# A change to a kernel

A Trainium2 kernel in raw Bass. Each change is traced through the code before it is run; then its result is given, and at the end why.

## The kernel

This version passes the check below.

~~~python
import concourse.bass as bass
from concourse import mybir
from contextlib import ExitStack
def adaln_moe_ffn_kernel(nc, x, cond, w0, b0, w1, b1, w2, b2, mix_w, mix_b, w_base, gate_w, lora_a, lora_b, out):
    f32, f32r = mybir.dt.float32, mybir.dt.float32r
    ALU = mybir.AluOpType
    ACT = mybir.ActivationFunctionType
    AX = mybir.AxisListType
    P = 128
    BATCH, CH, D = x.shape
    K = mix_w.shape[0]
    E, R, _ = lora_a.shape
    ER = E * R
    GA = ER + E
    SPT = P // CH
    TILES = BATCH // SPT
    C = D // P
    SLOTS = 4
    GROUPS = TILES // SLOTS
    QUAD = 32
    PARTS = P // QUAD
    HALF = D // 2
    WIDE = D + GA
    LOW = -3.0e38
    PER_ROUND = 8
    ROUNDS = CH // PER_ROUND
    x_tiles = x.rearrange("(t s) c d -> t (s c) d", s=SPT)
    out_tiles = out.rearrange("(t s) c d -> t (s c) d", s=SPT)
    ctx = ExitStack()
    with ctx:
        def sb(name, shape, dt=f32):
            return ctx.enter_context(nc.sbuf_tensor(name, shape, dt))
        def sem(name):
            return ctx.enter_context(nc.semaphore(name))
        ident = sb("ident", [P, P])
        ones = sb("ones", [P, P])
        ones_r = sb("ones_r", [P, P], f32r)
        cond_sb = sb("cond_sb", [P, P])
        condT = sb("condT", [P, P])
        w0_sb = sb("w0_sb", [P, P])
        w1_sb = sb("w1_sb", [P, P])
        w2_sb = sb("w2_sb", [P, K])
        b0_col = sb("b0_col", [P, 1])
        b1_col = sb("b1_col", [P, 1])
        b2_row = sb("b2_row", [1, K])
        h1T = sb("h1T", [P, P])
        h2T = sb("h2T", [P, P])
        att_max = sb("att_max", [P, 1])
        att_neg = sb("att_neg", [P, 1])
        att_exp = sb("att_exp", [P, K])
        att_sum = sb("att_sum", [P, 1])
        att_inv = sb("att_inv", [P, 1])
        att = sb("att", [P, K])
        att_parts = sb("att_parts", [P, PARTS, QUAD])
        attT = sb("attT", [P, BATCH], f32r)
        mix_raw = sb("mix_raw", [P, CH + 1, CH])
        mix_parts = sb("mix_parts", [P, CH + 1, CH])
        mix_reps = sb("mix_reps", [P, CH + 1, SPT, CH], f32r)
        warm = sb("warm", [P, 1])
        agg_bd = sb("agg_bd", [P, TILES, SPT, CH])
        agg_b = sb("agg_b", [P, TILES])
        w_nat = sb("w_nat", [P, C, D])
        wT_hi = sb("wT_hi", [P, C, WIDE], f32r)
        wT_lo = sb("wT_lo", [P, C, WIDE], f32r)
        ga_nat = sb("ga_nat", [GA, D])
        b_nat = sb("b_nat", [P, C, ER])
        b_twice = sb("b_twice", [P, C, 2, ER])
        bT_hi = sb("bT_hi", [P, D], f32r)
        bT_lo = sb("bT_lo", [P, D], f32r)
        w_sum = sb("w_sum", [P, D])
        ga_sum = sb("ga_sum", [P, GA])
        x_sb = sb("x_sb", [P, SLOTS, D])
        xb = sb("xb", [P, SLOTS, D])
        xb_part = sb("xb_part", [P, 2, D])
        y_hi = sb("y_hi", [P, 2, C, P], f32r)
        y_lo = sb("y_lo", [P, 2, C, P], f32r)
        ga = sb("ga", [P, GA + 6])
        top8 = sb("top8", [P, 8])
        taken = sb("taken", [P, 8])
        rest = sb("rest", [P, E + 6])
        chosen = sb("chosen", [P, E])
        gap = sb("gap", [P, 2, E])
        gap_exp = sb("gap_exp", [P, 2, E])
        gate = sb("gate", [P, E])
        gate_total = sb("gate_total", [P, 1])
        gate_inv = sb("gate_inv", [P, 1])
        hs = sb("hs", [P, ER])
        hs_parts = sb("hs_parts", [P, 2, 2, ER])
        hsT = sb("hsT", [P, 2, P], f32r)
        o_sb = sb("o_sb", [P, SLOTS, D])
        ps = ctx.enter_context(nc.psum_tensor("ps", [P, 8, 512], f32))
        YT, HT, OA, OB = 0, 2, 4, 6
        ident_ready, ones_ready = sem("ident_ready"), sem("ones_ready")
        raw_zeroed, bd_zeroed, warm_ready = sem("raw_zeroed"), sem("bd_zeroed"), sem("warm_ready")
        fill_step = sem("fill_step")
        cond_in, w0_in, w1_in, w2_in = sem("cond_in"), sem("w0_in"), sem("w1_in"), sem("w2_in")
        b0_in, b1_in, b2_in = sem("b0_in"), sem("b1_in"), sem("b2_in")
        mix_in, ga_in, b_in = sem("mix_in"), sem("ga_in"), sem("b_in")
        w_in = [sem(f"w_in{a}") for a in range(C)]
        mix_hi_ready, mix_parted, mix_ready = sem("mix_hi_ready"), sem("mix_parted"), sem("mix_ready")
        condT_ps, condT_ready = sem("condT_ps"), sem("condT_ready")
        h_ps, h_ready = sem("h_ps"), sem("h_ready")
        logits_ps, att_step, att_exp_ready = sem("logits_ps"), sem("att_step"), sem("att_exp_ready")
        att_ready, attT_ps, attT_ready = sem("att_ready"), sem("attT_ps"), sem("attT_ready")
        wT_ps, w_hi_ready, w_lo_ready = sem("wT_ps"), sem("w_hi_ready"), sem("w_lo_ready")
        gaT_ps, ga_hi_ready, ga_lo_ready = sem("gaT_ps"), sem("ga_hi_ready"), sem("ga_lo_ready")
        b_copied, bT_ps, b_hi_ready, b_lo_ready = sem("b_copied"), sem("bT_ps"), sem("b_hi_ready"), sem("b_lo_ready")
        agg_ps, agg_ready, aggb_ready = sem("agg_ps"), sem("agg_ready"), sem("aggb_ready")
        aggb_ps = sem("aggb_ps")
        wsum_ps, wsum_ready, gasum_ps, gasum_ready = sem("wsum_ps"), sem("wsum_ready"), sem("gasum_ps"), sem("gasum_ready")
        x_in = [sem(f"x_in{k}") for k in range(SLOTS)]
        stored = [sem(f"stored{k}") for k in range(SLOTS)]
        mixed = sem("mixed")
        yhi_ready, ylo_ready = sem("yhi_ready"), sem("ylo_ready")
        ga_done = sem("ga_done")
        gate_step = sem("gate_step")
        gap_ready, gap_exp_ready = sem("gap_ready"), sem("gap_exp_ready")
        hs_ready, hsT_ps, hsT_ready = sem("hs_ready"), sem("hsT_ps"), sem("hsT_ready")
        lora_done, half_ready, out_ready = sem("lora_done"), sem("half_ready"), sem("out_ready")
        xb_step, xb_ready = sem("xb_step"), sem("xb_ready")
        hs_step = sem("hs_step")
        LINKS = 8
        block = ctx.enter_context(nc.Block())
        @block.sync
        def _(sp):
            sp.dma_start(cond_sb[:], cond).then_inc(cond_in, 16)
            sp.dma_start(w0_sb[:], w0).then_inc(w0_in, 16)
            sp.dma_start(w1_sb[:], w1).then_inc(w1_in, 16)
            sp.wait_ge(raw_zeroed, 1)
            for q in range(PARTS):
                rows = slice(q * QUAD, q * QUAD + K)
                sp.dma_start(mix_raw[rows, 0:CH, :], mix_w.rearrange("k o i a -> k o (i a)")).then_inc(mix_in, 16)
                sp.dma_start(mix_raw[rows, CH, :], mix_b).then_inc(mix_in, 16)
            sp.dma_start(w2_sb[:], w2).then_inc(w2_in, 16)
            for a in range(C):
                sp.dma_start(w_nat[:, a], w_base[a * P:(a + 1) * P, :]).then_inc(w_in[a], 16)
            for k in range(SLOTS):
                sp.dma_start(x_sb[:, k], x_tiles[k]).then_inc(x_in[k], 16)
            def step(t, k, first, last, turn):
                if not first:
                    sp.wait_ge(out_ready, t)
                    sp.dma_start(out_tiles[t - 1], o_sb[:, (k - 1) % SLOTS]).then_inc(stored[(k - 1) % SLOTS], 16)
                if not turn:
                    sp.wait_ge(mixed, t + 1)
                    sp.wait_ge(xb_ready, t + 1)
                    sp.dma_start(x_sb[:, k], x_tiles[t + SLOTS]).then_inc(x_in[k], 16)
            for k in range(SLOTS):
                step(k, k, k == 0, False, False)
            with sp.Fori(1, GROUPS - 1) as g:
                for k in range(SLOTS):
                    step(g * SLOTS + k, k, False, False, False)
            for k in range(SLOTS):
                step((GROUPS - 1) * SLOTS + k, k, False, k == SLOTS - 1, True)
            sp.wait_ge(out_ready, TILES)
            sp.dma_start(out_tiles[TILES - 1], o_sb[:, SLOTS - 1]).then_inc(stored[SLOTS - 1], 16)
            for k in range(SLOTS):
                sp.wait_ge(stored[k], 16 * GROUPS)
        @block.gpsimd
        def _(pool):
            nc.gpsimd.memset(ident[:], 0.0).then_inc(fill_step, 1)
            pool.dma_start(b0_col[:], b0.rearrange("(p a) -> p a", a=1)).then_inc(b0_in, 16)
            pool.wait_ge(fill_step, 1)
            nc.gpsimd.affine_select(out=ident[:], in_=ident[:], compare_op=ALU.not_equal, fill=1.0, base=0,
                                    pattern=[[-1, P]], channel_multiplier=1).then_inc(ident_ready, 1)
            pool.dma_start(b1_col[:], b1.rearrange("(p a) -> p a", a=1)).then_inc(b1_in, 16)
            pool.dma_start(b2_row[:], b2.rearrange("(a k) -> a k", a=1)).then_inc(b2_in, 16)
            nc.gpsimd.memset(ones[:], 1.0).then_inc(ones_ready, 1)
            nc.gpsimd.memset(att_parts[:], 0.0).then_inc(ones_ready, 1)
            nc.gpsimd.memset(ones_r[:].bitcast(f32), 1.0).then_inc(ones_ready, 1)
            pool.dma_start(ga_nat[0:ER, :], lora_a.rearrange("e r d -> (e r) d")).then_inc(ga_in, 16)
            pool.dma_start(ga_nat[ER:GA, :], gate_w).then_inc(ga_in, 16)
            half = TILES // 2
            nc.gpsimd.memset(agg_bd[:, half:TILES], 0.0).then_inc(bd_zeroed, 1)
            for a in range(C):
                pool.dma_start(b_nat[:, a].rearrange("p (e r) -> p e r", e=E),
                               lora_b.rearrange("e (a p) r -> a p e r", p=P)[a]).then_inc(b_in, 16)
            nc.gpsimd.memset(ga[:], LOW).then_inc(ones_ready, 1)
            nc.gpsimd.memset(taken[:], LOW).then_inc(ones_ready, 1)
            pool.wait_ge(b_in, 16 * C)
            nc.gpsimd.tensor_copy(b_twice[:, :, 0], b_nat[:]).then_inc(b_copied, 1)
            nc.gpsimd.tensor_copy(b_twice[:, :, 1], b_nat[:]).then_inc(b_copied, 1)
            pool.wait_ge(wsum_ready, 1)
            pool.wait_ge(aggb_ready, SPT)
            def step(t, k, turn, peeled):
                pool.wait_ge(x_in[k], 16 * turn + 16)
                nc.gpsimd.tensor_tensor(xb_part[:, k % 2], w_sum[:],
                                        agg_b[:, bass.ds(t, 1)].to_broadcast([P, D]), ALU.mult).then_inc(xb_step, 1)
                pool.wait_ge(xb_step, t + 1)
                if not peeled:
                    pool.wait_ge(out_ready, t - SLOTS + 1)
                nc.gpsimd.tensor_tensor(xb[:, k], xb_part[:, k % 2], x_sb[:, k], ALU.add).then_inc(xb_ready, 1)
            for k in range(SLOTS):
                step(k, k, 0, True)
            with pool.Fori(1, GROUPS) as g:
                for k in range(SLOTS):
                    step(g * SLOTS + k, k, g, False)
        @block.scalar
        def _(act):
            act.wait_ge(warm_ready, 1)
            nc.scalar.activation(warm[:], warm[:], ACT.Gelu)
            def w_hi(a):
                act.wait_ge(wT_ps, a + 1)
                nc.scalar.activation(wT_hi[:, :, a * P:(a + 1) * P], ps[:, 2 + a % 2, :].rearrange("p (c n) -> p c n", c=C),
                                     ACT.Copy).then_inc(w_hi_ready, 1)
            def agg(r):
                bank = 4 + 2 * (r % 2)
                act.wait_ge(agg_ps, r + 1)
                for s in range(SPT):
                    rows = slice(s * CH, (s + 1) * CH)
                    src = ps[rows, bank:bank + 2, :].rearrange("p a n -> p (a n)") \
                        .rearrange("p (o t s) -> p s t o", s=SPT, t=TILES)[:, s]
                    nc.scalar.copy(agg_bd[rows, :, s, r * PER_ROUND:(r + 1) * PER_ROUND], src).then_inc(agg_ready, 1)
            act.wait_ge(h_ps, 1)
            act.wait_ge(b0_in, 16)
            nc.scalar.activation(h1T[:], ps[:, 0, P:2 * P], ACT.Gelu, bias=b0_col[:]).then_inc(h_ready, 1)
            act.wait_ge(h_ps, 2)
            act.wait_ge(b1_in, 16)
            nc.scalar.activation(h2T[:], ps[:, 0, 2 * P:3 * P], ACT.Gelu, bias=b1_col[:]).then_inc(h_ready, 1)
            act.wait_ge(att_step, 2)
            nc.scalar.activation(att_exp[:], ps[:, 0, 3 * P:3 * P + K], ACT.Exp, bias=att_neg[:],
                                 accum_out=att_sum[:]).then_inc(att_exp_ready, 1)
            w_hi(0)
            w_hi(1)
            act.wait_ge(gaT_ps, 1)
            nc.scalar.activation(wT_hi[:, :, D:WIDE], ps[:, 1, 0:C * GA].rearrange("p (c n) -> p c n", c=C),
                                 ACT.Copy).then_inc(ga_hi_ready, 1)
            act.wait_ge(bd_zeroed, 2)
            agg(0)
            w_hi(2)
            agg(1)
            w_hi(3)
            agg(2)
            agg(3)
            act.wait_ge(bT_ps, 1)
            nc.scalar.activation(bT_hi[:], ps[:, 2, :], ACT.Copy).then_inc(b_hi_ready, 1)
            act.wait_ge(gasum_ps, 1)
            nc.scalar.activation(ga_sum[:], ps[:, 3, 0:GA], ACT.Copy).then_inc(gasum_ready, 1)
            def yhi(t, k):
                act.wait_ge(mixed, t + 1)
                nc.scalar.activation(y_hi[:, k % 2], ps[:, YT + k % 2, :].rearrange("p (c n) -> p c n", c=C),
                                     ACT.Copy).then_inc(yhi_ready, 1)
            def copy_hsT(t, k):
                act.wait_ge(hsT_ps, t + 1)
                nc.scalar.activation(hsT[:, k % 2], ps[:, HT, 0:P], ACT.Copy, scale=2.0).then_inc(hsT_ready, 1)
            yhi(0, 0)
            yhi(1, 1)
            act.wait_ge(wsum_ps, 1)
            nc.scalar.activation(w_sum[:], ps[:, 3, :], ACT.Copy).then_inc(wsum_ready, 1)
            def step(t, k, first, last):
                if not first:
                    copy_hsT(t - 1, (k - 1) % SLOTS)
                act.wait_ge(gap_ready, t + 1)
                nc.scalar.activation(gap_exp[:, k % 2], gap[:, k % 2], ACT.Exp).then_inc(gap_exp_ready, 1)
                if not last:
                    yhi(t + 2, k)
            for k in range(SLOTS):
                step(k, k, k == 0, False)
            with act.Fori(1, GROUPS - 1) as g:
                for k in range(SLOTS):
                    step(g * SLOTS + k, k, False, False)
            for k in range(SLOTS):
                step((GROUPS - 1) * SLOTS + k, k, False, k >= SLOTS - 2)
            copy_hsT(TILES - 1, SLOTS - 1)
        @block.vector
        def _(dve):
            nc.vector.memset(warm[:], 0.0).then_inc(warm_ready, 1)
            nc.vector.memset(mix_raw[:], 0.0).then_inc(raw_zeroed, 1)
            half = TILES // 2
            nc.vector.memset(agg_bd[:, 0:half // 2], 0.0)
            dve.wait_ge(condT_ps, 1)
            nc.vector.tensor_copy(condT[:], ps[:, 0, 0:P]).then_inc(condT_ready, 1)
            nc.vector.memset(agg_bd[:, half // 2:half], 0.0).then_inc(bd_zeroed, 1)
            def w_lo(a):
                dve.wait_ge(w_hi_ready, a + 1)
                cols = slice(a * P, (a + 1) * P)
                nc.vector.tensor_tensor(wT_lo[:, :, cols], ps[:, 2 + a % 2, :].rearrange("p (c n) -> p c n", c=C),
                                        wT_hi[:, :, cols].bitcast(f32), ALU.subtract).then_inc(w_lo_ready, 1)
            dve.wait_ge(mix_in, 16 * 2 * PARTS)
            nc.vector.tensor_copy(mix_parts[:].bitcast(f32r), mix_raw[:]).then_inc(mix_hi_ready, 1)
            dve.wait_ge(mix_hi_ready, 1)
            los = slice(P // 2, P)
            nc.vector.tensor_tensor(mix_parts[los], mix_raw[los], mix_parts[los], ALU.subtract).then_inc(mix_parted, 1)
            dve.wait_ge(logits_ps, 1)
            nc.vector.reduce_max(att_max[:], ps[:, 0, 3 * P:3 * P + K], AX.X).then_inc(att_step, 1)
            dve.wait_ge(att_step, 1)
            nc.vector.tensor_scalar(att_neg[:], att_max[:], -1.0, None, ALU.mult).then_inc(att_step, 1)
            dve.wait_ge(mix_parted, 1)
            reps = mix_parts[:].rearrange("p (o a) i -> p o a i", a=1).to_broadcast([P, CH + 1, SPT, CH])
            nc.vector.tensor_copy(mix_reps[:, 0:CH // 2], reps[:, 0:CH // 2]).then_inc(mix_ready, 1)
            dve.wait_ge(att_exp_ready, 1)
            nc.vector.reciprocal(att_inv[:], att_sum[:]).then_inc(att_step, 1)
            dve.wait_ge(att_step, 3)
            nc.vector.tensor_scalar(att[:], att_exp[:], att_inv[:], None, ALU.mult).then_inc(att_step, 1)
            dve.wait_ge(att_step, 4)
            dve.wait_ge(ones_ready, 2)
            pairs = att_parts[:].rearrange("p (a h) n -> p a h n", h=2)
            twice = att[:].rearrange("p (a n) -> p a n", a=1).to_broadcast([P, 2, K])
            nc.vector.tensor_copy(pairs[:, :, 0, 0:K].bitcast(f32r), twice).then_inc(att_step, 1)
            dve.wait_ge(att_step, 5)
            nc.vector.tensor_tensor(pairs[:, :, 1, 0:K], twice, pairs[:, :, 0, 0:K], ALU.subtract).then_inc(att_ready, 1)
            dve.wait_ge(attT_ps, 1)
            nc.vector.tensor_copy(attT[:], ps[:, 0, 0:BATCH]).then_inc(attT_ready, 1)
            nc.vector.tensor_copy(mix_reps[:, CH // 2:CH + 1], reps[:, CH // 2:CH + 1]).then_inc(mix_ready, 1)
            w_lo(0)
            w_lo(1)
            dve.wait_ge(ga_hi_ready, 1)
            nc.vector.tensor_tensor(wT_lo[:, :, D:WIDE], ps[:, 1, 0:C * GA].rearrange("p (c n) -> p c n", c=C),
                                    wT_hi[:, :, D:WIDE].bitcast(f32), ALU.subtract).then_inc(ga_lo_ready, 1)
            w_lo(2)
            w_lo(3)
            dve.wait_ge(aggb_ps, 1)
            for s in range(SPT):
                rows = slice(s * CH, (s + 1) * CH)
                nc.vector.tensor_copy(agg_b[rows, :], ps[rows, 0, 256:256 + BATCH]
                                      .rearrange("p (t s) -> p s t", s=SPT)[:, s]).then_inc(aggb_ready, 1)
            dve.wait_ge(b_hi_ready, 1)
            nc.vector.tensor_tensor(bT_lo[:], ps[:, 2, :], bT_hi[:].bitcast(f32), ALU.subtract).then_inc(b_lo_ready, 1)
            dve.wait_ge(gasum_ready, 1)
            dve.wait_ge(ones_ready, 5)
            dve.wait_ge(aggb_ready, SPT)
            def ylo(t, k):
                dve.wait_ge(yhi_ready, t + 1)
                nc.vector.tensor_tensor(y_lo[:, k % 2], ps[:, YT + k % 2, :].rearrange("p (c n) -> p c n", c=C),
                                        y_hi[:, k % 2].bitcast(f32), ALU.subtract).then_inc(ylo_ready, 1)
            def link(ins, t, n):
                ins.then_inc(gate_step, 1)
                dve.wait_ge(gate_step, LINKS * t + n)
            def choose(t, k):
                bank, gp = OB + k % 2, k % 2
                scalar = agg_b[:, bass.ds(t, 1)]
                dve.wait_ge(ga_done, t + 1)
                link(nc.vector.scalar_tensor_tensor(
                    out=ga[:, ER:GA], in0=ga_sum[:, ER:GA], scalar=scalar,
                    in1=ps[:, bank, HALF + ER:HALF + GA], op0=ALU.mult, op1=ALU.add), t, 1)
                nc.vector.scalar_tensor_tensor(
                    out=ga[:, 0:ER], in0=ga_sum[:, 0:ER], scalar=scalar,
                    in1=ps[:, bank, HALF:HALF + ER], op0=ALU.mult, op1=ALU.add).then_inc(gate_step, 1)
                link(nc.vector.max(top8[:], ga[:, ER:GA]), t, 3)
                link(nc.vector.tensor_copy(taken[:, 0:2], top8[:, 0:2]), t, 4)
                nc.vector.tensor_scalar(gap[:, gp], ga[:, ER:GA], top8[:, 0:1], None, ALU.subtract).then_inc(gap_ready, 1)
                link(nc.vector.match_replace(rest[:], taken[:], ga[:, ER:GA + 6], LOW), t, 5)
                nc.vector.tensor_tensor(chosen[:], rest[:, 0:E], ga[:, ER:GA], ALU.not_equal).then_inc(gate_step, 1)
            def scale(t, k):
                gp = k % 2
                dve.wait_ge(gate_step, LINKS * t + 6)
                dve.wait_ge(gap_exp_ready, t + 1)
                link(nc.vector.scalar_tensor_tensor(out=gate[:], in0=gap_exp[:, gp], scalar=1.0, in1=chosen[:],
                                                    op0=ALU.mult, op1=ALU.mult, accum_out=gate_total[:]), t, 7)
                link(nc.vector.reciprocal(gate_inv[:], gate_total[:]), t, 8)
                nc.vector.scalar_tensor_tensor(
                    out=hs[:].rearrange("p (e r) -> p e r", e=E), in0=ga[:, 0:ER].rearrange("p (e r) -> p e r", e=E),
                    scalar=gate_inv[:], in1=gate[:].rearrange("p (e a) -> p e a", a=1).to_broadcast([P, E, R]),
                    op0=ALU.mult, op1=ALU.mult).then_inc(hs_step, 1)
                dve.wait_ge(hs_step, 2 * t + 1)
                nc.vector.tensor_copy(hs_parts[:, gp, 0].bitcast(f32r), hs[:]).then_inc(hs_step, 1)
                dve.wait_ge(hs_step, 2 * t + 2)
                nc.vector.tensor_tensor(hs_parts[:, gp, 1], hs[:], hs_parts[:, gp, 0], ALU.subtract).then_inc(hs_ready, 1)
            def finish(t, k, turn, peeled):
                dve.wait_ge(lora_done, t + 1)
                dve.wait_ge(xb_ready, t + 1)
                if not peeled:
                    dve.wait_ge(stored[k], 16 * turn)
                nc.vector.tensor_tensor(o_sb[:, k, HALF:D], ps[:, OB + k % 2, 0:HALF], xb[:, k, HALF:D],
                                        ALU.add).then_inc(half_ready, 1)
                nc.vector.tensor_tensor(o_sb[:, k, 0:HALF], ps[:, OA + k % 2, 0:HALF], xb[:, k, 0:HALF],
                                        ALU.add).then_inc(out_ready, 1)
            ylo(0, 0)
            ylo(1, 1)
            def step(t, k, turn, first, last, peeled):
                choose(t, k)
                if not first:
                    back = 1 if k == 0 else 0
                    finish(t - 1, (k - 1) % SLOTS, turn - back, peeled)
                scale(t, k)
                if not last:
                    ylo(t + 2, k)
            for k in range(SLOTS):
                step(k, k, 0, k == 0, False, True)
            for k in range(SLOTS):
                step(SLOTS + k, k, 1, False, False, k == 0)
            with dve.Fori(2, GROUPS - 1) as g:
                for k in range(SLOTS):
                    step(g * SLOTS + k, k, g, False, False, False)
            for k in range(SLOTS):
                step((GROUPS - 1) * SLOTS + k, k, GROUPS - 1, False, k >= SLOTS - 2, False)
            finish(TILES - 1, SLOTS - 1, GROUPS - 1, False)
        @block.tensor
        def _(pe):
            def turn_w(a):
                pe.wait_ge(w_in[a], 16)
                if a >= 2:
                    pe.wait_ge(w_lo_ready, a - 1)
                for c in range(C):
                    last = nc.tensor.transpose(ps[:, 2 + a % 2, c * P:(c + 1) * P], w_nat[:, a, c * P:(c + 1) * P],
                                               ident[:])
                last.then_inc(wT_ps, 1)
            pe.wait_ge(ident_ready, 1)
            pe.wait_ge(cond_in, 16)
            nc.tensor.transpose(ps[:, 0, 0:P], cond_sb[:], ident[:]).then_inc(condT_ps, 1)
            pe.wait_ge(condT_ready, 1)
            pe.wait_ge(w0_in, 16)
            nc.tensor.matmul(ps[:, 0, P:2 * P], w0_sb[:], condT[:], start=True, stop=True).then_inc(h_ps, 1)
            pe.wait_ge(h_ready, 1)
            pe.wait_ge(w1_in, 16)
            nc.tensor.matmul(ps[:, 0, 2 * P:3 * P], w1_sb[:], h1T[:], start=True, stop=True).then_inc(h_ps, 1)
            pe.wait_ge(h_ready, 2)
            pe.wait_ge(w2_in, 16)
            pe.wait_ge(b2_in, 16)
            pe.wait_ge(ones_ready, 1)
            nc.tensor.matmul(ps[:, 0, 3 * P:3 * P + K], h2T[:], w2_sb[:], start=True, stop=False)
            nc.tensor.matmul(ps[:, 0, 3 * P:3 * P + K], ones[0:1, :], b2_row[:], start=False, stop=True).then_inc(logits_ps, 1)
            turn_w(0)
            turn_w(1)
            pe.wait_ge(att_ready, 1)
            nc.tensor.transpose(ps[:, 0, 0:BATCH], att_parts[:].rearrange("p a n -> p (a n)"), ident[:]).then_inc(attT_ps, 1)
            pe.wait_ge(ga_in, 32)
            for c in range(C):
                last = nc.tensor.transpose(ps[:, 1, c * GA:(c + 1) * GA], ga_nat[:, c * P:(c + 1) * P],
                                           ident[0:GA, 0:GA])
            last.then_inc(gaT_ps, 1)
            pe.wait_ge(attT_ready, 1)
            def kernels(o):
                return mix_reps[:, o].rearrange("p s i -> p (s i)")
            def agg(r):
                bank = 4 + 2 * (r % 2)
                if r >= 2:
                    pe.wait_ge(agg_ready, SPT * (r - 1))
                for n in range(PER_ROUND):
                    at = (n % (PER_ROUND // 2)) * BATCH
                    last = nc.tensor.matmul(ps[:, bank + n // (PER_ROUND // 2), at:at + BATCH],
                                            kernels(r * PER_ROUND + n), attT[:], start=True, stop=True)
                last.then_inc(agg_ps, 1)
            pe.wait_ge(mix_ready, 1)
            agg(0)
            agg(1)
            turn_w(2)
            pe.wait_ge(mix_ready, 2)
            agg(2)
            turn_w(3)
            agg(3)
            nc.tensor.matmul(ps[:, 0, 256:256 + BATCH], kernels(CH), attT[:], start=True, stop=True).then_inc(aggb_ps, 1)
            pe.wait_ge(b_copied, 2)
            pe.wait_ge(w_lo_ready, C)
            for a in range(C):
                last = nc.tensor.transpose(ps[:, 2, a * P:(a + 1) * P], b_twice[:, a].rearrange("p h n -> p (h n)"), ident[:])
            last.then_inc(bT_ps, 1)
            pe.wait_ge(ga_lo_ready, 1)
            for c in range(C):
                nc.tensor.matmul(ps[:, 3, 0:GA], ones_r[:], wT_hi[:, c, D:WIDE], start=(c == 0), stop=False)
                last = nc.tensor.matmul(ps[:, 3, 0:GA], ones_r[:], wT_lo[:, c, D:WIDE], start=False, stop=(c == C - 1))
            last.then_inc(gasum_ps, 1)
            def mix(t, k, turn):
                pe.wait_ge(x_in[k], 16 * turn + 16)
                rhs = agg_bd[:].rearrange("p t s o -> p t (s o)")[:, bass.ds(t, 1), :].rearrange("p t n -> p (t n)")
                for c in range(C):
                    last = nc.tensor.matmul(ps[:, YT + k % 2, c * P:(c + 1) * P], x_sb[:, k, c * P:(c + 1) * P],
                                            rhs, start=True, stop=True)
                last.then_inc(mixed, 1)
            def base(t, k, out, cols):
                for c in range(C):
                    hi, lo = y_hi[:, k % 2, c], y_lo[:, k % 2, c]
                    nc.tensor.matmul(out, hi, wT_hi[:, c, cols], start=(c == 0), stop=False)
                    nc.tensor.matmul(out, hi, wT_lo[:, c, cols], start=False, stop=False)
                    last = nc.tensor.matmul(out, lo, wT_hi[:, c, cols], start=False, stop=(c == C - 1))
                return last
            def lora(t, k):
                pe.wait_ge(hsT_ready, t + 1)
                for bank, cols in ((OB, slice(HALF, D)), (OA, slice(0, HALF))):
                    out = ps[:, bank + k % 2, 0:HALF]
                    nc.tensor.matmul(out, hsT[:, k % 2], bT_hi[:, cols], start=False, stop=False, skip_group_check=True)
                    last = nc.tensor.matmul(out, hsT[:, k % 2], bT_lo[:, cols], start=False, stop=True,
                                            skip_group_check=True)
                last.then_inc(lora_done, 1)
            def turn_hs(t, k):
                pe.wait_ge(hs_ready, t + 1)
                nc.tensor.transpose(ps[:, HT, 0:P], hs_parts[:, k % 2].rearrange("p h n -> p (h n)"),
                                    ident[:]).then_inc(hsT_ps, 1)
            def step(t, k, turn, first, last, peeled):
                pe.wait_ge(yhi_ready, t + 1)
                pe.wait_ge(ylo_ready, t + 1)
                if not peeled:
                    pe.wait_ge(half_ready, t - 1)
                base(t, k, ps[:, OB + k % 2, 0:HALF + GA], slice(HALF, WIDE)).then_inc(ga_done, 1)
                if not first:
                    turn_hs(t - 1, (k - 1) % SLOTS)
                if not peeled:
                    pe.wait_ge(out_ready, t - 1)
                base(t, k, ps[:, OA + k % 2, 0:HALF], slice(0, HALF))
                if not first:
                    lora(t - 1, (k - 1) % SLOTS)
                if not last:
                    mix(t + 2, (k + 2) % SLOTS, turn + (1 if k >= SLOTS - 2 else 0))
            pe.wait_ge(agg_ready, SPT * ROUNDS)
            pe.wait_ge(aggb_ready, SPT)
            mix(0, 0, 0)
            mix(1, 1, 0)
            pe.wait_ge(gasum_ready, 1)
            for c in range(C):
                nc.tensor.matmul(ps[:, 3, :], ones_r[:], wT_hi[:, c, 0:D], start=(c == 0), stop=False)
                last = nc.tensor.matmul(ps[:, 3, :], ones_r[:], wT_lo[:, c, 0:D], start=False, stop=(c == C - 1))
            last.then_inc(wsum_ps, 1)
            pe.wait_ge(b_lo_ready, 1)
            for k in range(SLOTS):
                step(k, k, 0, k == 0, False, k < 2)
            with pe.Fori(1, GROUPS - 1) as g:
                for k in range(SLOTS):
                    step(g * SLOTS + k, k, g, False, False, False)
            for k in range(SLOTS):
                step((GROUPS - 1) * SLOTS + k, k, GROUPS - 1, False, k >= SLOTS - 2, False)
            turn_hs(TILES - 1, SLOTS - 1)
            lora(TILES - 1, SLOTS - 1)
_INS = ["x", "cond_128", "L0_cond_W0", "L0_cond_b0", "L0_cond_W1", "L0_cond_b1", "L0_cond_W2", "L0_cond_b2",
        "L0_cond_weight", "L0_cond_bias_k", "L0_ffn_W_base", "L0_ffn_gate_W", "L0_ffn_A", "L0_ffn_B"]
def kernel(**inputs):
    import numpy as _np
    import concourse.bacc as _bacc
    from concourse import mybir as _mybir
    from concourse.bass_utils import run_bass_kernel_spmd as _run
    nc = _bacc.Bacc("TRN2", target_bir_lowering=False, num_devices=1)
    arrays, args = {}, []
    for name in _INS:
        a = _np.ascontiguousarray(inputs[name])
        arrays[f"in_{name}_dram"] = a
        args.append(nc.dram_tensor(f"in_{name}_dram", a.shape, _mybir.dt.from_np(a.dtype), kind="ExternalInput").ap())
    args.append(nc.dram_tensor("out_dram", inputs["x"].shape, _mybir.dt.float32, kind="ExternalOutput").ap())
    adaln_moe_ffn_kernel(nc, *args)
    r = _run(nc, [arrays], core_ids=[0])
    return r.results[0]["out_dram"]
~~~

## The check

Each version is built for the chip and then run in the instruction-level simulator with its race detector on. The run must end, and the outputs must be finite and agree with the reference within bounds. A version can fail by a data race, a semaphore race, a deadlock, NaN or inf, wrong values, a read of memory that it has not written, or a refusal by the build. The simulator fills memory that was never written with NaN and refuses most reads of bytes that still belong to an earlier tile.

## Change 1, to the kernel above

~~~diff
--- before.py
+++ after.py
@@ -22,8 +22,8 @@
     HALF = D // 2
     WIDE = D + GA
     LOW = -3.0e38
-    PER_ROUND = 8
-    ROUNDS = CH // PER_ROUND
+    OPB = P // CH
+    BLOCKS = CH // OPB
     x_tiles = x.rearrange("(t s) c d -> t (s c) d", s=SPT)
     out_tiles = out.rearrange("(t s) c d -> t (s c) d", s=SPT)
     ctx = ExitStack()
@@ -54,8 +54,8 @@
         att_parts = sb("att_parts", [P, PARTS, QUAD])
         attT = sb("attT", [P, BATCH], f32r)
         mix_raw = sb("mix_raw", [P, CH + 1, CH])
-        mix_parts = sb("mix_parts", [P, CH + 1, CH])
-        mix_reps = sb("mix_reps", [P, CH + 1, SPT, CH], f32r)
+        mix_parts = sb("mix_parts", [P, CH + 1, CH], f32r)
+        agg_nat = sb("agg_nat", [P, CH + 1, CH])
         warm = sb("warm", [P, 1])
         agg_bd = sb("agg_bd", [P, TILES, SPT, CH])
         agg_b = sb("agg_b", [P, TILES])
@@ -94,10 +94,10 @@
         raw_zeroed, bd_zeroed, warm_ready = sem("raw_zeroed"), sem("bd_zeroed"), sem("warm_ready")
         fill_step = sem("fill_step")
         cond_in, w0_in, w1_in, w2_in = sem("cond_in"), sem("w0_in"), sem("w1_in"), sem("w2_in")
-        b0_in, b1_in, b2_in = sem("b0_in"), sem("b1_in"), sem("b2_in")
+        mixb_in, b0_in, b1_in, b2_in = sem("mixb_in"), sem("b0_in"), sem("b1_in"), sem("b2_in")
         mix_in, ga_in, b_in = sem("mix_in"), sem("ga_in"), sem("b_in")
         w_in = [sem(f"w_in{a}") for a in range(C)]
-        mix_hi_ready, mix_parted, mix_ready = sem("mix_hi_ready"), sem("mix_parted"), sem("mix_ready")
+        mix_hi_ready, mix_parted, mixb_ready = sem("mix_hi_ready"), sem("mix_parted"), sem("mixb_ready")
         condT_ps, condT_ready = sem("condT_ps"), sem("condT_ready")
         h_ps, h_ready = sem("h_ps"), sem("h_ready")
         logits_ps, att_step, att_exp_ready = sem("logits_ps"), sem("att_step"), sem("att_exp_ready")
@@ -105,8 +105,9 @@
         wT_ps, w_hi_ready, w_lo_ready = sem("wT_ps"), sem("w_hi_ready"), sem("w_lo_ready")
         gaT_ps, ga_hi_ready, ga_lo_ready = sem("gaT_ps"), sem("ga_hi_ready"), sem("ga_lo_ready")
         b_copied, bT_ps, b_hi_ready, b_lo_ready = sem("b_copied"), sem("bT_ps"), sem("b_hi_ready"), sem("b_lo_ready")
-        agg_ps, agg_ready, aggb_ready = sem("agg_ps"), sem("agg_ready"), sem("aggb_ready")
-        aggb_ps = sem("aggb_ps")
+        nat_ps, nat_by_act, nat_by_dve = sem("nat_ps"), sem("nat_by_act"), sem("nat_by_dve")
+        aggT_ps, agg_by_act, agg_by_dve = sem("aggT_ps"), sem("agg_by_act"), sem("agg_by_dve")
+        aggb_ps, aggb_ready = sem("aggb_ps"), sem("aggb_ready")
         wsum_ps, wsum_ready, gasum_ps, gasum_ready = sem("wsum_ps"), sem("wsum_ready"), sem("gasum_ps"), sem("gasum_ready")
         x_in = [sem(f"x_in{k}") for k in range(SLOTS)]
         stored = [sem(f"stored{k}") for k in range(SLOTS)]
@@ -126,14 +127,18 @@
             sp.dma_start(cond_sb[:], cond).then_inc(cond_in, 16)
             sp.dma_start(w0_sb[:], w0).then_inc(w0_in, 16)
             sp.dma_start(w1_sb[:], w1).then_inc(w1_in, 16)
+            sp.dma_start(w2_sb[:], w2).then_inc(w2_in, 16)
             sp.wait_ge(raw_zeroed, 1)
             for q in range(PARTS):
                 rows = slice(q * QUAD, q * QUAD + K)
                 sp.dma_start(mix_raw[rows, 0:CH, :], mix_w.rearrange("k o i a -> k o (i a)")).then_inc(mix_in, 16)
-                sp.dma_start(mix_raw[rows, CH, :], mix_b).then_inc(mix_in, 16)
-            sp.dma_start(w2_sb[:], w2).then_inc(w2_in, 16)
             for a in range(C):
                 sp.dma_start(w_nat[:, a], w_base[a * P:(a + 1) * P, :]).then_inc(w_in[a], 16)
+            for q in range(PARTS):
+                sp.dma_start(mix_raw[q * QUAD:q * QUAD + K, CH, :], mix_b).then_inc(mixb_in, 16)
+            for a in range(C):
+                sp.dma_start(b_nat[:, a].rearrange("p (e r) -> p e r", e=E),
+                             lora_b.rearrange("e (a p) r -> a p e r", p=P)[a]).then_inc(b_in, 16)
             for k in range(SLOTS):
                 sp.dma_start(x_sb[:, k], x_tiles[k]).then_inc(x_in[k], 16)
             def step(t, k, first, last, turn):
@@ -171,9 +176,13 @@
             pool.dma_start(ga_nat[ER:GA, :], gate_w).then_inc(ga_in, 16)
             half = TILES // 2
             nc.gpsimd.memset(agg_bd[:, half:TILES], 0.0).then_inc(bd_zeroed, 1)
-            for a in range(C):
-                pool.dma_start(b_nat[:, a].rearrange("p (e r) -> p e r", e=E),
-                               lora_b.rearrange("e (a p) r -> a p e r", p=P)[a]).then_inc(b_in, 16)
+            pool.wait_ge(mixb_in, 16 * PARTS)
+            nc.gpsimd.tensor_copy(mix_parts[:, CH], mix_raw[:, CH]).then_inc(fill_step, 1)
+            pool.wait_ge(fill_step, 2)
+            los = slice(P // 2, P)
+            nc.gpsimd.tensor_tensor(mix_parts[los, CH], mix_raw[los, CH], mix_parts[los, CH].bitcast(f32),
+                                    ALU.subtract).then_inc(mixb_ready, 1)
+            pool.wait_ge(mixb_ready, 1)
             nc.gpsimd.memset(ga[:], LOW).then_inc(ones_ready, 1)
             nc.gpsimd.memset(taken[:], LOW).then_inc(ones_ready, 1)
             pool.wait_ge(b_in, 16 * C)
@@ -194,6 +203,13 @@
             with pool.Fori(1, GROUPS) as g:
                 for k in range(SLOTS):
                     step(g * SLOTS + k, k, g, False)
+        def agg_pieces(s):
+            rows = slice(s * CH, (s + 1) * CH)
+            for o in range(OPB):
+                src = ps[o * CH:(o + 1) * CH, 6:8, :].rearrange("p a n -> p (a n)") \
+                    .rearrange("p (j t s) -> p s t j", s=SPT, t=TILES)[:, s]
+                dst = agg_bd[rows, :, s, :].rearrange("p t (j o) -> p o t j", o=OPB)[:, o]
+                yield dst, src
         @block.scalar
         def _(act):
             act.wait_ge(warm_ready, 1)
@@ -202,14 +218,6 @@
                 act.wait_ge(wT_ps, a + 1)
                 nc.scalar.activation(wT_hi[:, :, a * P:(a + 1) * P], ps[:, 2 + a % 2, :].rearrange("p (c n) -> p c n", c=C),
                                      ACT.Copy).then_inc(w_hi_ready, 1)
-            def agg(r):
-                bank = 4 + 2 * (r % 2)
-                act.wait_ge(agg_ps, r + 1)
-                for s in range(SPT):
-                    rows = slice(s * CH, (s + 1) * CH)
-                    src = ps[rows, bank:bank + 2, :].rearrange("p a n -> p (a n)") \
-                        .rearrange("p (o t s) -> p s t o", s=SPT, t=TILES)[:, s]
-                    nc.scalar.copy(agg_bd[rows, :, s, r * PER_ROUND:(r + 1) * PER_ROUND], src).then_inc(agg_ready, 1)
             act.wait_ge(h_ps, 1)
             act.wait_ge(b0_in, 16)
             nc.scalar.activation(h1T[:], ps[:, 0, P:2 * P], ACT.Gelu, bias=b0_col[:]).then_inc(h_ready, 1)
@@ -221,16 +229,18 @@
                                  accum_out=att_sum[:]).then_inc(att_exp_ready, 1)
             w_hi(0)
             w_hi(1)
+            act.wait_ge(nat_ps, 1)
+            nc.scalar.copy(agg_nat[:, 0:CH // 2].rearrange("p o i -> p (o i)"), ps[:, 4, :]).then_inc(nat_by_act, 1)
             act.wait_ge(gaT_ps, 1)
             nc.scalar.activation(wT_hi[:, :, D:WIDE], ps[:, 1, 0:C * GA].rearrange("p (c n) -> p c n", c=C),
                                  ACT.Copy).then_inc(ga_hi_ready, 1)
             act.wait_ge(bd_zeroed, 2)
-            agg(0)
+            act.wait_ge(aggT_ps, 1)
+            for s in (2, 3):
+                for dst, src in agg_pieces(s):
+                    nc.scalar.copy(dst, src).then_inc(agg_by_act, 1)
             w_hi(2)
-            agg(1)
             w_hi(3)
-            agg(2)
-            agg(3)
             act.wait_ge(bT_ps, 1)
             nc.scalar.activation(bT_hi[:], ps[:, 2, :], ACT.Copy).then_inc(b_hi_ready, 1)
             act.wait_ge(gasum_ps, 1)
@@ -275,18 +285,16 @@
                 cols = slice(a * P, (a + 1) * P)
                 nc.vector.tensor_tensor(wT_lo[:, :, cols], ps[:, 2 + a % 2, :].rearrange("p (c n) -> p c n", c=C),
                                         wT_hi[:, :, cols].bitcast(f32), ALU.subtract).then_inc(w_lo_ready, 1)
-            dve.wait_ge(mix_in, 16 * 2 * PARTS)
-            nc.vector.tensor_copy(mix_parts[:].bitcast(f32r), mix_raw[:]).then_inc(mix_hi_ready, 1)
+            dve.wait_ge(mix_in, 16 * PARTS)
+            nc.vector.tensor_copy(mix_parts[:, 0:CH], mix_raw[:, 0:CH]).then_inc(mix_hi_ready, 1)
             dve.wait_ge(mix_hi_ready, 1)
             los = slice(P // 2, P)
-            nc.vector.tensor_tensor(mix_parts[los], mix_raw[los], mix_parts[los], ALU.subtract).then_inc(mix_parted, 1)
+            nc.vector.tensor_tensor(mix_parts[los, 0:CH], mix_raw[los, 0:CH], mix_parts[los, 0:CH].bitcast(f32),
+                                    ALU.subtract).then_inc(mix_parted, 1)
             dve.wait_ge(logits_ps, 1)
             nc.vector.reduce_max(att_max[:], ps[:, 0, 3 * P:3 * P + K], AX.X).then_inc(att_step, 1)
             dve.wait_ge(att_step, 1)
             nc.vector.tensor_scalar(att_neg[:], att_max[:], -1.0, None, ALU.mult).then_inc(att_step, 1)
-            dve.wait_ge(mix_parted, 1)
-            reps = mix_parts[:].rearrange("p (o a) i -> p o a i", a=1).to_broadcast([P, CH + 1, SPT, CH])
-            nc.vector.tensor_copy(mix_reps[:, 0:CH // 2], reps[:, 0:CH // 2]).then_inc(mix_ready, 1)
             dve.wait_ge(att_exp_ready, 1)
             nc.vector.reciprocal(att_inv[:], att_sum[:]).then_inc(att_step, 1)
             dve.wait_ge(att_step, 3)
@@ -300,19 +308,25 @@
             nc.vector.tensor_tensor(pairs[:, :, 1, 0:K], twice, pairs[:, :, 0, 0:K], ALU.subtract).then_inc(att_ready, 1)
             dve.wait_ge(attT_ps, 1)
             nc.vector.tensor_copy(attT[:], ps[:, 0, 0:BATCH]).then_inc(attT_ready, 1)
-            nc.vector.tensor_copy(mix_reps[:, CH // 2:CH + 1], reps[:, CH // 2:CH + 1]).then_inc(mix_ready, 1)
             w_lo(0)
+            dve.wait_ge(nat_ps, 2)
+            nc.vector.tensor_copy(agg_nat[:, CH // 2:CH + 1].rearrange("p o i -> p (o i)"),
+                                  ps[:, 5:7, :].rearrange("p a n -> p (a n)")[:, 0:CH * (CH // 2 + 1)]).then_inc(nat_by_dve, 1)
             w_lo(1)
             dve.wait_ge(ga_hi_ready, 1)
             nc.vector.tensor_tensor(wT_lo[:, :, D:WIDE], ps[:, 1, 0:C * GA].rearrange("p (c n) -> p c n", c=C),
                                     wT_hi[:, :, D:WIDE].bitcast(f32), ALU.subtract).then_inc(ga_lo_ready, 1)
+            dve.wait_ge(bd_zeroed, 2)
+            dve.wait_ge(aggT_ps, 1)
+            for s in (0, 1):
+                for dst, src in agg_pieces(s):
+                    nc.vector.tensor_copy(dst, src).then_inc(agg_by_dve, 1)
+            dve.wait_ge(aggb_ps, 1)
+            for s in range(SPT):
+                nc.vector.tensor_copy(agg_b[s * CH:(s + 1) * CH, :], ps[0:CH, 0, 256:256 + BATCH]
+                                      .rearrange("p (t s) -> p s t", s=SPT)[:, s]).then_inc(aggb_ready, 1)
             w_lo(2)
             w_lo(3)
-            dve.wait_ge(aggb_ps, 1)
-            for s in range(SPT):
-                rows = slice(s * CH, (s + 1) * CH)
-                nc.vector.tensor_copy(agg_b[rows, :], ps[rows, 0, 256:256 + BATCH]
-                                      .rearrange("p (t s) -> p s t", s=SPT)[:, s]).then_inc(aggb_ready, 1)
             dve.wait_ge(b_hi_ready, 1)
             nc.vector.tensor_tensor(bT_lo[:], ps[:, 2, :], bT_hi[:].bitcast(f32), ALU.subtract).then_inc(b_lo_ready, 1)
             dve.wait_ge(gasum_ready, 1)
@@ -413,32 +427,29 @@
             turn_w(1)
             pe.wait_ge(att_ready, 1)
             nc.tensor.transpose(ps[:, 0, 0:BATCH], att_parts[:].rearrange("p a n -> p (a n)"), ident[:]).then_inc(attT_ps, 1)
+            pe.wait_ge(attT_ready, 1)
+            pe.wait_ge(mix_parted, 1)
+            half = CH // 2
+            nc.tensor.matmul(ps[:, 4, :], attT[:], mix_parts[:, 0:half].rearrange("p o i -> p (o i)"),
+                             start=True, stop=True).then_inc(nat_ps, 1)
+            nc.tensor.matmul(ps[:, 5, :], attT[:], mix_parts[:, half:CH].rearrange("p o i -> p (o i)"),
+                             start=True, stop=True)
+            pe.wait_ge(mixb_ready, 1)
+            nc.tensor.matmul(ps[:, 6, 0:CH], attT[:], mix_parts[:, CH], start=True, stop=True).then_inc(nat_ps, 1)
             pe.wait_ge(ga_in, 32)
             for c in range(C):
                 last = nc.tensor.transpose(ps[:, 1, c * GA:(c + 1) * GA], ga_nat[:, c * P:(c + 1) * P],
                                            ident[0:GA, 0:GA])
             last.then_inc(gaT_ps, 1)
-            pe.wait_ge(attT_ready, 1)
-            def kernels(o):
-                return mix_reps[:, o].rearrange("p s i -> p (s i)")
-            def agg(r):
-                bank = 4 + 2 * (r % 2)
-                if r >= 2:
-                    pe.wait_ge(agg_ready, SPT * (r - 1))
-                for n in range(PER_ROUND):
-                    at = (n % (PER_ROUND // 2)) * BATCH
-                    last = nc.tensor.matmul(ps[:, bank + n // (PER_ROUND // 2), at:at + BATCH],
-                                            kernels(r * PER_ROUND + n), attT[:], start=True, stop=True)
-                last.then_inc(agg_ps, 1)
-            pe.wait_ge(mix_ready, 1)
-            agg(0)
-            agg(1)
+            pe.wait_ge(nat_by_act, 1)
+            pe.wait_ge(nat_by_dve, 1)
+            for j in range(BLOCKS):
+                last = nc.tensor.transpose(ps[:, 6 + j // 4, (j % 4) * P:(j % 4 + 1) * P],
+                                           agg_nat[:, j * OPB:(j + 1) * OPB].rearrange("p o i -> p (o i)"), ident[:])
+            last.then_inc(aggT_ps, 1)
+            nc.tensor.transpose(ps[0:CH, 0, 256:256 + BATCH], agg_nat[:, CH], ident[:]).then_inc(aggb_ps, 1)
             turn_w(2)
-            pe.wait_ge(mix_ready, 2)
-            agg(2)
             turn_w(3)
-            agg(3)
-            nc.tensor.matmul(ps[:, 0, 256:256 + BATCH], kernels(CH), attT[:], start=True, stop=True).then_inc(aggb_ps, 1)
             pe.wait_ge(b_copied, 2)
             pe.wait_ge(w_lo_ready, C)
             for a in range(C):
@@ -490,7 +501,8 @@
                     lora(t - 1, (k - 1) % SLOTS)
                 if not last:
                     mix(t + 2, (k + 2) % SLOTS, turn + (1 if k >= SLOTS - 2 else 0))
-            pe.wait_ge(agg_ready, SPT * ROUNDS)
+            pe.wait_ge(agg_by_act, BLOCKS)
+            pe.wait_ge(agg_by_dve, BLOCKS)
             pe.wait_ge(aggb_ready, SPT)
             mix(0, 0, 0)
             mix(1, 1, 0)
~~~

### Trace

1. Hunks in order.
- `PER_ROUND`, `ROUNDS` give way to `OPB = P // CH`, `BLOCKS = CH // OPB`.
- `mix_parts` becomes f32r; `mix_reps` is replaced by `agg_nat` [P, CH+1, CH] f32.
- New semaphores `mixb_in`, `mixb_ready`, `nat_ps`, `nat_by_act`, `nat_by_dve`, `aggT_ps`, `agg_by_act`, `agg_by_dve`; `mix_ready`, `agg_ps`, `agg_ready` go.
- SP: `w2` load moves up; `mix_b` loads move to `mixb_in`; `b_nat` loads move from Pool to SP.
- Pool: splits row CH of `mix_parts` into hi and lo, increments `fill_step`, `mixb_ready`.
- `agg_pieces(s)`: copies from banks 6:8 into `agg_bd`.
- ACT: `agg` removed; copies bank 4 to `agg_nat`; runs pieces s = 2, 3.
- DVE: split covers rows 0:CH only; copies banks 5:7 to `agg_nat`; runs pieces s = 0, 1; the `agg_b` copy reads partitions 0:CH and moves ahead of `w_lo(2)`.
- PE: three matmuls into banks 4, 5, 6; transposes into banks 6, 7 and bank 0; final waits on `agg_by_act`, `agg_by_dve`.

2. Shapes. The passing code calls `agg(0..3)` with 8 per round, so CH = 32. `cond_sb` is [128,128] and BATCH fills `attT` from a 128-wide transpose, so BATCH = 128. Then SPT = 4, TILES = 32, OPB = 4, BLOCKS = 8. Each s yields OPB = 4 pieces, so ACT raises `agg_by_act` to 2 × 4 = 8 and DVE raises `agg_by_dve` to 8. Both equal `BLOCKS`, and PE's waits can be met.

3. DMA counts. `mix_in` now gets 4 DMAs, 64, and DVE waits `16 * PARTS` = 64. `mixb_in` gets 64 and Pool waits 64. Both sets follow `sp.wait_ge(raw_zeroed, 1)`, so the memset of `mix_raw` is complete. `b_in` reaches 16·C from SP, and Pool still waits for it before the `b_twice` copies. All waits are for full counts.

4. Pool split. `fill_step` is 1 after the `ident` memset and waited on; the copy makes it 2, and `pool.wait_ge(fill_step, 2)` orders the subtract after it. PE reads `mix_parts[:, CH]` after `pe.wait_ge(mixb_ready, 1)`. DVE writes only rows 0:CH, disjoint bytes. Whether GpSimd may write an f32r output: the Trainium skill does not say, and the builder's check is not among the printed lines.

5. The natural matmuls. Output partitions are batch (M = 128); bank 4 gets 16 × 32 = 512 columns, bank 5 likewise, bank 6 columns 0:32. `nat_ps` is 1 after the first and 2 after the third. The Trainium skill, "TensorE: Matmul & The Clock Gate", states that matmuls start and end in program order, so value 2 covers bank 5. ACT reads bank 4 while PE writes 5 and 6: different banks. DVE reads 32 × 17 = 544 columns: all of bank 5 and 0:32 of bank 6, all written. `agg_nat` rows 0:16 come from ACT, rows 16:33 from DVE, and PE waits `nat_by_act` and `nat_by_dve` before reading them or overwriting bank 6. That hazard is closed.

6. Values. Transpose j puts `agg_nat[b, 4j+o, i]` on partition 32·o + i, column 128·j + b of the two-bank view, for j = 0 (bank 6, 0:128) to j = 7 (bank 7, 384:512). `src` splits columns as (j t s) with b = 4t + s. `dst` is partition 32·s + i, tile t, block s, channel 4j + o. This matches the earlier layout of `agg_bd`. The bias transpose gives partition = channel, column 256 + b, and `agg_b[32s + c, t]` takes column 4t + s. The indices agree.

7. Who reads banks 6 and 7 after `aggT_ps`? ACT: `act.wait_ge(aggT_ps, 1)`, then `nc.scalar.copy(dst, src)` for s = 2, 3. DVE: `dve.wait_ge(aggT_ps, 1)`, then `nc.vector.tensor_copy(dst, src)` for s = 0, 1. The source is `ps[o * CH:(o + 1) * CH, 6:8, :]`. Its partitions depend on o, not on s. For every s, o = 0..3 covers quadrants 0..3, and j = 0..7 spans both banks. ACT's first piece (s = 2, o = 0) and DVE's first piece (s = 0, o = 0) both read quadrant 0 of banks 6 and 7, at interleaved columns.

8. Does anything order the two sets? Before its pieces, DVE last waits on `ga_hi_ready` 1, `bd_zeroed` 2 and `aggT_ps` 1. `ga_hi_ready` is incremented by the ACT instruction ahead of ACT's pieces, so it says nothing about them. DVE's next wait on ACT is `w_hi_ready` 3 in `w_lo(2)`, which comes after DVE's own pieces. ACT waits on `bd_zeroed` 2 and `aggT_ps` 1; the DVE share of `bd_zeroed` comes from an early memset. `agg_by_act` and `agg_by_dve` are waited on by PE alone. So both engines are released by the same increment onto the same bank × quadrant. The Trainium skill, "PSUM — Partial Sum Buffer", states that two engines on one bank and quadrant at once collide, a ScalarE read against a VectorE read included and even at disjoint columns, and that colliding readers mostly get wrong data. Within one bank only different quadrants are safe at the same time, and no semaphore holds the engines in different quadrants. This is a PSUM bank conflict. In the earlier version ACT alone read these banks in the `agg` rounds.

9. Writes to `agg_bd`. ACT writes partitions 64:128, DVE 0:64. Both wait `bd_zeroed` 2, one increment from Pool's memset and one from DVE's second memset. DVE's first memset carries no increment and is covered by sitting on the same queue ahead of the second memset, whose increment both engines wait for. No overlap between the two engines arises here.

10. Bank 0, columns 256:384. PE's bias transpose follows `attT_ready` (DVE's last read of bank 0), and ACT's Exp read precedes `att_ready` through `att_exp_ready`. DVE reads after `aggb_ps`, and `mix(0)` overwrites bank 0 after `aggb_ready` 4. Bank 1 is read by DVE's `wT_lo` subtract before `ga_lo_ready`, which PE waits on before `mix(1)`.

11. Deadlock? PE: `nat_by_dve` needs `w_lo(0)` (needs `w_hi(0)`, from `turn_w(0)`, already issued) and `nat_ps` 2. `turn_w(2)` needs `w_lo_ready` 1 and `turn_w(3)` needs 2; both precede DVE's pieces. ACT's pieces need only `aggT_ps`, raised before `turn_w(2)`. Pool's `mixb_in` comes from SP, which waits only on `raw_zeroed` by then. Removed waits (`agg_ready`, `mix_ready`) went with their buffers; the later writes to banks 6 and 7 in `base` follow `agg_by_act` and `agg_by_dve` 8. No cycle forms.

12. Weighing. Counts, initialisation and indices close. The f32r writes on Pool and the partition-shifted copies rest on builder checks that are not printed, so they carry no verdict, though a refusal would come first. The unordered ACT and DVE reads of banks 6 and 7 in the same quadrants (steps 7, 8) lack ordering on every schedule. The forecast is a failure by PSUM bank conflict at the `agg_pieces` copies.

Verdict before the run: it fails with a data race (chance of passing: 22 in 100).

### Result

The version failed with a data race.

~~~text
PsumBankConflict: PSUM bank conflict (core 0): Activation READ(ps) and the earlier DVE READ(ps) both use PSUM bank 6, partitions 0-31, and nothing orders them: the earlier instruction is DVE instruction #23 and engine Activation is only synchronized with DVE instructions through #16.
Prior Instruction I-467 : DVE TensorCopy out=[dt.float32@agg_bd_set+131104:[[4096, 32], [128, 32], [4, 8]]] in=[dt.float32@ps_set+3073:[[4096, 32], [4, 32], [128, 8]]]  update:S[agg_by_dve]++1
Current Instruction I-315 : ACT TensorCopy wait:S[aggT_ps]>=1 out=[dt.float32@agg_bd_set+262208:[[4096, 32], [128, 32], [4, 8]]] in=[dt.float32@ps_set+3074:[[4096, 32], [4, 32], [128, 8]]]  update:S[agg_by_act]++1
~~~

## Trying a fix

Steps 7 and 8 found it. The message's DVE #23 (I-467, raising `agg_by_dve`) and Activation's I-315 (raising `agg_by_act`) are the two first pieces, both o = 0, on bank 6, partitions 0-31; Activation knows DVE only through #16.

~~~diff
--- before.py
+++ after.py
@@ -204,7 +204,7 @@
                 for k in range(SLOTS):
                     step(g * SLOTS + k, k, g, False)
-        def agg_pieces(s):
-            rows = slice(s * CH, (s + 1) * CH)
-            for o in range(OPB):
+        def agg_pieces(blocks, quads):
+            for s, o in [(s, o) for s in blocks for o in quads]:
+                rows = slice(s * CH, (s + 1) * CH)
                 src = ps[o * CH:(o + 1) * CH, 6:8, :].rearrange("p a n -> p (a n)") \
                     .rearrange("p (j t s) -> p s t j", s=SPT, t=TILES)[:, s]
@@ -237,7 +237,9 @@
             act.wait_ge(bd_zeroed, 2)
             act.wait_ge(aggT_ps, 1)
-            for s in (2, 3):
-                for dst, src in agg_pieces(s):
-                    nc.scalar.copy(dst, src).then_inc(agg_by_act, 1)
+            for dst, src in agg_pieces((2, 3), (2, 3)):
+                nc.scalar.copy(dst, src).then_inc(agg_by_act, 1)
+            act.wait_ge(agg_by_dve, BLOCKS // 2)
+            for dst, src in agg_pieces((2, 3), (0, 1)):
+                nc.scalar.copy(dst, src).then_inc(agg_by_act, 1)
             w_hi(2)
             w_hi(3)
@@ -319,7 +321,9 @@
             dve.wait_ge(bd_zeroed, 2)
             dve.wait_ge(aggT_ps, 1)
-            for s in (0, 1):
-                for dst, src in agg_pieces(s):
-                    nc.vector.tensor_copy(dst, src).then_inc(agg_by_dve, 1)
+            for dst, src in agg_pieces((0, 1), (0, 1)):
+                nc.vector.tensor_copy(dst, src).then_inc(agg_by_dve, 1)
+            dve.wait_ge(agg_by_act, BLOCKS // 2)
+            for dst, src in agg_pieces((0, 1), (2, 3)):
+                nc.vector.tensor_copy(dst, src).then_inc(agg_by_dve, 1)
             dve.wait_ge(aggb_ps, 1)
             for s in range(SPT):
~~~

DVE starts on quadrants 0 and 1, ACT on 2 and 3; each crosses over only after the other's first four increments, so no quadrant is read by both unordered. Both first halves precede both new waits, so no cycle forms, and both totals stay 8 for PE. Destinations stay on disjoint partitions. The remaining risk is a hidden fault in the f32r split on Pool or in the values, which the first failure may have hidden. Chance of passing: 85 in 100.

The patched version passed the check.

The run confirms that, with the two cross waits, no quadrant of banks 6 and 7 is read by both engines unordered, and that the first failure hid no second fault that the check finds; the patched version was not run on a chip. The patch cures the fault and keeps the split by s. Each second half waits for the other engine's first. "the two first pieces" is false for DVE: I-467 is its fifth (s = 1, o = 0).

## Why change 1 failed

The rule comes from the Trainium skill, "PSUM — Partial Sum Buffer": two engines on one bank and quadrant collide, read against read and disjoint columns included, while different quadrants of one bank run clean. Before the change only ACT read these banks here. By the same page a chip running the failing version would raise `PSUM_COLLISION` and mostly return wrong data where an ACT copy and a DVE copy read one bank and quadrant at the same time (not run).

The trace in hindsight. Steps 7 and 8 decided it. One clause of step 11 is false: in the failing version ACT's pieces need `bd_zeroed` 2 as well as `aggT_ps`, as step 8 says; both of its increments come early, so the finding of no deadlock stands. Step 2 inferred BATCH = 128 and TILES = 32, since the shapes are not printed; the [128, 32] and [128, 8] patterns in the message agree with them. The doubts of steps 4 and 12, on the f32r write from Pool and the partition-shifted copies, are settled for the check: the build accepted both, and the patched version passed with them. On a chip they were not run.

To carry over. When the evacuation of PSUM is split between ScalarE and VectorE, work out the source bank and quadrant that each engine reads, not only the destination rows; the sets must be disjoint or a semaphore must order them, even though both engines only read.
